# A change to a kernel

A Trainium2 kernel in raw Bass. Each change is traced through the code before it is run; then its result is given, and at the end why.

## The kernel

This version passes the check below. Lines that stand in the diff are not repeated here, as marked.

~~~python
from contextlib import ExitStack
from itertools import accumulate
import concourse.bass as bass
from concourse import mybir
# ... lines 5 to 11 stand in the diff
COLUMNS = GATHERED + ONE_HOT
CH = 256
NCH = B // CH
TILES = CH // 128
GROUPS = CH // 4
FW = F + 1
KT = 8
KP = ROWS // KT
SPLIT = KP // 16 * 16
# ... lines 21 to 37 stand in the diff
TR_SLOTS = TILES * TR_HALF
PAIRS = (NO + 1) // 2
# ... lines 40 to 79 stand in the diff
    return i % ROW_RING, landed
def wait(eng, sem, value):
    if value > 0:
        eng.wait_ge(sem, value)
def dlrm_tower(nc, dense_t, ids_gather, ids_one_hot, tables, w1_dense, w1_z, w2, b2, w3, out):
    f32, f32r, i32 = mybir.dt.float32, mybir.dt.float32r, mybir.dt.int32
    ALU, ACT = mybir.AluOpType, mybir.ActivationFunctionType
    ctx = ExitStack()
    with ctx:
        def sb(name, shape, dt=f32):
            return ctx.enter_context(nc.sbuf_tensor(name, shape, dt))
        def banks(name, n):
            return [ctx.enter_context(nc.psum_tensor(f"{name}{i}", [128, 512], f32)) for i in range(n)]
        def sem(name):
            return ctx.enter_context(nc.semaphore(name))
        ident = sb("ident", [128, 128])
        first_row = sb("first_row", [128, 1])
        table_hi = sb("table_hi", [128, NO, KT, D], f32r)
        table_lo = sb("table_lo", [128, NO, KT, D], f32r)
        idx = sb("idx", [128, NCH * TILES * NG], i32)
        rows = sb("rows", [128, ROW_RING, TR_TABLES, D])
        idb = sb("idb", [128, ID_RING, 2, CH], i32)
        one_hot = sb("one_hot", [128, OH_RING, CH], f32r)
# ... lines 103 to 141 stand in the diff
        oh_used = sem("oh_used")
        t_done = sem("t_done")
        et_copied = sem("et_copied")
# ... lines 145 to 153 stand in the diff
        h1_hi_done = sem("h1_hi_done")
        h1_split = sem("h1_split")
        h2_sums = sem("h2_sums")
        h2_done = sem("h2_done")
        y_sums = sem("y_sums")
        y_copied = sem("y_copied")
        y_out = sem("y_out")
        waits_apart = sem("waits_apart")
        block = ctx.enter_context(nc.Block())
        def apart(eng):
            eng.sem_inc(waits_apart, 1)
        def et_tile(tile):
# ... lines 166 to 181 stand in the diff
                c, i = divmod(pair, PAIRS)
                before, half = divmod(pair - ID_RING, PAIRS)
                wait(sp, oh_ready, (before * NO + min(2 * half + 2, NO)) * KT)
                n = min(2, NO - 2 * i)
                src = ids_one_hot[c:c + 1, 2 * i:2 * i + n, :]
                sp.dma_start(idb[:, pair % ID_RING, 0:n, :], src.broadcast_to([128, n, CH]))\
                    .then_inc(idb_in[pair % ID_RING], 16)
            def load_dense(c):
                wait(sp, xt_copied, c - 1)
                wait(sp, x_split, c - 1)
                sp.dma_start(xt[c % 2][:, :], dense_t[:, c * CH:(c + 1) * CH]).then_inc(xt_in[c % 2], 16)
            first = TILES * NG
            sp.dma_start(idx[:, 0:first], ids_gather[:, 0:first]).then_inc(idx_in[0], 16)
            load_ids(0)
            for n, f in enumerate(ONE_HOT):
                if n >= STAGES:
                    sp.wait_ge(table_lo_done, n - STAGES + 1)
                src = tables[f].rearrange("(p k) d -> p k d", k=KT)
                sp.dma_start(table[n][0:SPLIT], src[0:SPLIT]).then_inc(table_in[n], 16)
# ... lines 201 to 226 stand in the diff
            nc.gpsimd.iota(first_row[:, :], [[0, 1]], base=0, channel_multiplier=KT,
                           allow_small_or_imprecise_dtypes=True).then_inc(consts, 1)
            pool.wait_ge(consts, 2)
            nc.gpsimd.affine_select(out=ident[:, :], in_=ident[:, :], compare_op=ALU.not_equal, fill=1.0,
                                    base=0, pattern=[[-1, 128]], channel_multiplier=1).then_inc(consts, 1)
            pool.wait_ge(idx_in[0], 16)
            for i in range(NCH * TR_SLOTS):
                if i == TR_SLOTS:
                    pool.wait_ge(idx_in[1], 16)
                wait(pool, t_done, i - ROW_RING + 1)
                apart(pool)
                tile, j = divmod(i, TR_HALF)
                for n in range(SIZES[j]):
                    k = FIELD_AT[j] + n
                    nc.gpsimd.indirect_dma_start(
# ... lines 242 to 247 stand in the diff
                act.wait_ge(table_in[n], 32)
                nc.scalar.copy(table_hi[0:KP, n], table[n][0:KP]).then_inc(table_hi_done, 1)
            for n in range(STAGES):
                table_hi_part(n)
            for kind, c, n in PLAN:
                if kind == "O" and n == 0:
                    wait(act, g_done, (c - 1) * G_BANKS + G_BANKS // 2)
                    if c == 1:
                        act.wait_ge(table_lo_done, NO)
# ... lines 257 to 269 stand in the diff
                    last.then_inc(et_copied, 1)
                if kind == "O" and c == 0 and n + STAGES < NO:
                    table_hi_part(n + STAGES)
# ... lines 273 to 279 stand in the diff
                    bank = n // 2
# ... lines 281 to 303 stand in the diff
                        nc.scalar.activation(h1_parts[0][:, 2 * half:2 * half + 2, :],
                                             m_ps[half][:, :].rearrange("p (m b) -> p m b", m=2), ACT.Relu)\
                            .then_inc(h1_hi_done, 1)
                if kind == "M":
                    act.wait_ge(h2_sums, c + 1)
                    wait(act, y_out, c * 16)
                    for m in range(2):
                        last = nc.scalar.activation(h2[:, m, :], m_ps[0][:, m * CH:(m + 1) * CH], ACT.Relu,
                                                    bias=b2s[:, m:m + 1])
                    last.then_inc(h2_done, 1)
                if kind == "Y":
                    act.wait_ge(y_sums, c + 1)
                    nc.scalar.copy(y, m_ps[1][0:1, 0:CH]).then_inc(y_copied, 1)
                    act.wait_ge(y_copied, c + 1)
                    act.dma_start(out[:, c * CH:(c + 1) * CH], y).then_inc(y_out, 16)
            act.wait_ge(y_out, NCH * 16)
        @block.vector
        def _(dve):
            for bank in g_ps:
                nc.vector.memset(bank[:, 0:G_GROUPS * F], 0.0).then_inc(g_cleared, 1)
            def split_parts(parts, src, hi_done, count, done):
                hi, lo = parts
                nc.vector.tensor_copy(hi, src).then_inc(hi_done, 1)
                dve.wait_ge(hi_done, count)
                nc.vector.tensor_tensor(lo, src, hi.bitcast(f32), ALU.subtract).then_inc(done, 1)
            def table_lo_part(n):
                dve.wait_ge(table_hi_done, n + 1)
                nc.vector.tensor_tensor(table_lo[0:KP, n], table[n][0:KP], table_hi[0:KP, n].bitcast(f32),
                                        ALU.subtract).then_inc(table_lo_done, 1)
            def build(unit):
                c, n = divmod(unit, NO)
                pair = c * PAIRS + n // 2
                if n % 2 == 0:
                    dve.wait_ge(idb_in[pair % ID_RING], (pair // ID_RING + 1) * 16)
                for k in range(KT):
                    at = unit * KT + k
                    wait(dve, oh_used, at - OH_RING + 1)
                    nc.vector.tensor_scalar(one_hot[0:KP, at % OH_RING, :], idb[0:KP, pair % ID_RING, n % 2, :],
                                            first_row[0:KP, 0:1], float(k), ALU.subtract, ALU.is_equal)\
# ... lines 343 to 384 stand in the diff
                        hi, lo = [t[:, 2 * half:2 * half + 2, :] for t in h1_parts]
                        nc.vector.scalar_tensor_tensor(lo, m_ps[half][:, :].rearrange("p (m b) -> p m b", m=2), 0.0,
                                                       hi.bitcast(f32), ALU.max, ALU.subtract).then_inc(h1_split, 1)
# ... lines 388 to 396 stand in the diff
                        rhs = zt_parts[b][:, k - 1, :] if k else x_parts[b][:, :]
                        last = nc.tensor.matmul(m_ps[m // 2][:, m % 2 * CH:(m % 2 + 1) * CH],
                                                w1_parts[a][:, k, m * 128:(m + 1) * 128], rhs,
                                                start=k == m % 2 == 0 and (a, b) == (0, 0),
                                                stop=k == KZ and m % 2 == 1 and (a, b) == (0, 1))
# ... lines 402 to 418 stand in the diff
                        for part in (table_hi, table_lo):
                            last = nc.tensor.matmul(ps[:, n % 2 * CH:(n % 2 + 1) * CH], part[0:KP, n, k, :],
                                                    one_hot[0:KP, at % OH_RING, :], start=k == 0 and part is table_hi,
                                                    stop=k == KT - 1 and part is table_lo)
                        last.then_inc(oh_used, 1)
                if kind == "G":
                    bank = n // 2
                    if c == 0 and n == 0:
                        pe.wait_ge(g_cleared, 2)
                    if n % (G_STEPS // 2) == 0:
                        slot = (n // (G_STEPS // 2) + 1) * TR_HALF - 1
                        pe.wait_ge(et_copied, max(EMPTIED["T", c, slot], EMPTIED["O", c, (NO - 1) // 2 * 2]) + 1)
                        pe.wait_ge(xt_copied, c + 1)
                    if n % 2 == 0:
                        wait(pe, g_copied, c * G_BANKS + bank - 1)
                    e = et_tile(TILES * c + n // (G_STEPS // 2))
# ... lines 435 to 468 stand in the diff
                    pe.wait_ge(x_split, c + 1)
                    wait(pe, h1_split, 2 * c)
# ... lines 471 to 477 stand in the diff
                        for k in range(4):
                            if m == 0 and k == 0:
                                pe.wait_ge(h1_split, 2 * c + 1)
                            if m == 0 and k == 2:
                                pe.wait_ge(h1_split, 2 * c + 2)
                            for a, b in ((0, 0), (1, 0), (0, 1)):
                                last = nc.tensor.matmul(m_ps[0][:, m * CH:(m + 1) * CH],
                                                        w2_parts[a][:, k, m * 128:(m + 1) * 128],
                                                        h1_parts[b][:, k, :],
                                                        start=k == 0 and (a, b) == (0, 0),
                                                        stop=k == 3 and (a, b) == (0, 1))
                    last.then_inc(h2_sums, 1)
                if kind == "Y":
                    pe.wait_ge(h2_done, c + 1)
                    for k in range(H2 // 128):
                        last = nc.tensor.matmul(m_ps[1][0:1, 0:CH], w3s[:, k:k + 1], h2[:, k, :],
                                                start=k == 0, stop=k == H2 // 128 - 1)
                    last.then_inc(y_sums, 1)
def kernel(**inputs):
    import numpy as np
    import concourse.bacc as bacc
    from concourse.bass_utils import run_bass_kernel_spmd
    nc = bacc.Bacc("TRN2", target_bir_lowering=False, num_devices=1)
    arrays = {}
    def give(name, a):
        a = np.ascontiguousarray(a)
# ... lines 504 to 516 stand in the diff
        give("ids_one_hot", one_hot),
        [give(f"tbl_{f}_in", np.asarray(inputs[f"tbl_{f}"])) for f in range(F)],
        give("w1_dense", np.concatenate([w1[:D], w1[D + F + NPAIR:]])),
        give("w1_z", w1_z),
        give("w2", np.asarray(inputs["W_top2"])),
        give("b2", np.asarray(inputs["b_top2"]).reshape(H2 // 128, 128).T),
        give("w3", np.asarray(inputs["W_top3"]).reshape(H2 // 128, 128).T),
    ]
    out = nc.dram_tensor("out", (1, B), mybir.dt.float32, kind="ExternalOutput").ap()
    dlrm_tower(nc, *args, out)
    r = run_bass_kernel_spmd(nc, [arrays], core_ids=[0])
    return r.results[0]["out"].reshape(B, 1)
~~~

## The check

Each version is built for the chip and then run in the instruction-level simulator with its race detector on. The run must end, and the outputs must be finite and agree with the reference within bounds. A version can fail by a data race, a semaphore race, a deadlock, NaN or inf, wrong values, a read of memory that it has not written, or a refusal by the build. The simulator fills memory that was never written with NaN and refuses most reads of bytes that still belong to an earlier tile.

## Change 1, to the kernel above

~~~diff
--- before.py
+++ after.py
@@ -5,7 +5,7 @@
 B, F, D = 2048, 26, 128
 H1, H2 = 512, 256
 NPAIR = F * (F - 1) // 2
-ONE_HOT = (1, 3, 4, 5, 6, 10, 12, 14, 16)
+ONE_HOT = (1, 3, 4, 5, 6, 10, 12, 14, 16, 17)
 ROWS = 1000
 GATHERED = tuple(f for f in range(F) if f not in ONE_HOT)
 NO, NG = len(ONE_HOT), len(GATHERED)
@@ -21,17 +21,18 @@
 TILE_W = 128 * FW
 ET_TILES = 3
 PHASE = [(step[0], int(step[1:])) for step in (
-    "T0 G4 G5 O5 T1 G6 G7 X0 O6 T2 A0 A1 O7 T3 A2 A3 O8 Z0 Z1 K0 T4 Z2 K1 "
-    "T5 G0 G1 K2 T6 G2 G3 T7 O0 T8 O1 M0 O2 T9 O3 Y0 O4").split()]
+    "T0 O5 G4 G5 O6 G6 G7 T1 X0 O7 D0 D1 O8 T2 Z0 D2 K0 O9 T3 D3 D4 D5 Z1 K1 G0 G1 T4 D6 O0 G2 G3 D7 O1 T5 D8 "
+    "O2 Z2 T6 K2 O3 T7 O4 M0 Y0").split()]
 AHEAD = 5
+LAST_SP, LAST_ACT, LAST_POOL = (0, 1), (2,), (3,)
 G_STEPS = 8
 def later(kind, n):
     if kind == "O" and n < AHEAD:
         return 1
-    return -1 if kind in "AZXKMY" or kind == "G" and n >= G_STEPS // 2 else 0
-PLAN = [(kind, p + later(kind, n), n) for p in range(-1, NCH + 1) for kind, n in PHASE
+    return -1 if kind in "DZXKMY" or kind == "G" and n >= G_STEPS // 2 else 0
+PLAN = [(kind, p + later(kind, n), n) for p in range(-1, NCH + 2) for kind, n in PHASE
         if 0 <= p + later(kind, n) < NCH]
-SIZES = (4, 4, 3, 3, 3)
+SIZES = (4, 4, 4, 4)
 FIELD_AT = list(accumulate(SIZES, initial=0))
 TR_TABLES = max(SIZES)
 TR_HALF = len(SIZES)
@@ -40,40 +41,36 @@
 G_BANKS = 4
 G_GROUPS = GROUPS // G_BANKS
 ID_RING = 2
-OH_RING = 16
+OH_RING = 12
 ROW_RING = 6
-STAGES = 4
+STAGES = 5
 def ends_pair(n):
     return n % 2 == 1 or n == NO - 1
 STARTED = [x for x in PLAN if x[0] == "T" or x[0] == "O" and x[2] % 2 == 0]
 SLOT = {x: i for i, x in enumerate(STARTED)}
 EMPTIED = {(kind, c, n - n % 2 if kind == "O" else n): i for i, (kind, c, n) in enumerate(
     x for x in PLAN if x[0] == "T" or x[0] == "O" and ends_pair(x[2]))}
-A_BANKS = -(-F // 8)
-PACKS = [(i // 8, (i, i + 2), i // 4 * 4 + 1 + i % 2) for i in range(F - 2) if i % 4 < 2] + \
-    [(A_BANKS - 1, (i,), i + 1) for i in (F - 2, F - 1)]
-PACK_AT = list(accumulate([len(cols) * (FW - f) for _, cols, f in PACKS], initial=0))
-KZ = -(-PACK_AT[-1] // 128)
+BLOCKS = ((6, 4, 0, 0), (14, 4, 0, 80), (10, 4, 1, 0), (0, 2, 1, 64), (22, 2, 1, 116), (24, 2, 1, 124),
+          (2, 2, 2, 0), (4, 2, 2, 48), (18, 4, 2, 92))
+KZ = 3
 ZW = KZ * 128
-A_USES = A_BANKS + KZ
-W_LOADS = 16 * (KZ + 5)
-W_READY = 3 + 2 * (1 + KZ)
+W_READY = 1 + 2 * (KZ + 2)
+BIAS_ROW = ZW - 1
+QUARTERS = 4
+ET_BANKS = 4
+LANDED = [16 * QUARTERS * sum(block[2] == part for block in BLOCKS) for part in range(KZ)]
 def z_inputs():
-    rows = []
-    for _, cols, f in PACKS:
-        for i in cols:
-            for j in range(f, FW):
+    rows = [-1] * ZW
+    for i0, n, part, at in BLOCKS:
+        for j in range(i0 + 1, FW):
+            for i in range(i0, i0 + n):
+                r = part * 128 + at + (j - i0 - 1) * n + i - i0
                 if j == F:
-                    rows.append(D + COLUMNS[i])
+                    rows[r] = D + COLUMNS[i]
                 elif j > i:
                     a, b = sorted((COLUMNS[i], COLUMNS[j]))
-                    rows.append(D + F + a * (F - 1) - a * (a - 1) // 2 + b - a - 1)
-                else:
-                    rows.append(-1)
-    return rows + [-1] * (ZW - len(rows))
-def a_use(c, i):
-    use = c * A_USES + i
-    return use % 2, use // 2 + 1
+                    rows[r] = D + F + a * (F - 1) - a * (a - 1) // 2 + b - a - 1
+    return rows
 def rows_use(c, n):
     i = c * TR_SLOTS + n
     landed = sum(16 * SIZES[j % TR_HALF] for j in range(i % ROW_RING, i + 1, ROW_RING))
@@ -103,39 +100,41 @@
         xt = [sb(f"xt{i}", [128, CH]) for i in range(2)]
         et = sb("et", [128, ET_TILES * TILE_W])
         gram = sb("gram", [128, GROUPS * F])
-        spare = et[:, (ET_TILES - 1) * TILE_W:]
-        staging = [spare[:, n * KT * D:(n + 1) * KT * D] for n in range(STAGES - 1)] + [gram[:, 0:KT * D]]
-        table = [staging[n % STAGES].rearrange("p (k d) -> p k d", k=KT) for n in range(NO)]
-        raw = [n for n in range(NO) if n % STAGES < STAGES - 1]
-        w2_raw = staging[raw[-2] % STAGES]
-        w1_late = staging[raw[-1] % STAGES]
-        w1_again = w1_late[:, 0:H1]
-        z = sb("z", [128, 4, ZW])
+        zt_raw = sb("zt_raw", [128, KZ, CH])
         x_parts = [sb(f"x_{part}", [128, CH], f32r) for part in ("hi", "lo")]
         zt_parts = [sb(f"zt_{part}", [128, KZ, CH], f32r) for part in ("hi", "lo")]
         h1_parts = [sb(f"h1_{part}", [128, H1 // 128, CH], f32r) for part in ("hi", "lo")]
         h2 = sb("h2", [128, H2 // 128, CH])
         y = h2[0:1, 0, :]
+        spare = et[:, (ET_TILES - 1) * TILE_W:]
+        raw = sb("raw", [128, 1024])
+        W = KT * D
+        staging = [spare[:, i * W:(i + 1) * W] for i in range(3)] + \
+            [raw[:, i * W:(i + 1) * W] for i in range(STAGES - 4)] + [gram[:, 0:W]]
+        table = [staging[n % STAGES].rearrange("p (k d) -> p k d", k=KT) for n in range(NO)]
+        flat_h2, flat_z = [t[:, :, :].rearrange("p a b -> p (a b)") for t in (h2, zt_raw)]
+        w1_raw = [flat_h2, flat_z[:, 0:H1], raw[:, 0:H1], spare[:, W:W + H1]]
+        w1_again = raw[:, H1:2 * H1]
+        w2_raw = spare[:, 0:W]
         w1_parts = [sb(f"w1_{part}", [128, 1 + KZ, H1], f32r) for part in ("hi", "lo")]
-        flat_z = z[:, :, :].rearrange("p a b -> p (a b)")
-        w1_raw = [flat_z[:, i * H1:(i + 1) * H1] for i in range(KZ)] + [w1_late[:, H1:2 * H1]]
         w2_parts = [sb(f"w2_{part}", [128, H1 // 128, H2], f32r) for part in ("hi", "lo")]
         w3s = sb("w3s", [128, H2 // 128])
         b2s = sb("b2s", [128, H2 // 128])
-        et_ps = banks("et_ps", 2)
+        et_ps = banks("et_ps", ET_BANKS)
         g_ps = banks("g_ps", 2)
-        a_ps = banks("a_ps", 2)
         m_ps = banks("m_ps", 2)
         idx_in = [sem(f"idx_in{i}") for i in range(2)]
         idb_in = [sem(f"idb_in{i}") for i in range(ID_RING)]
         table_in = [sem(f"table_in{n}") for n in range(NO)]
         xt_in = [sem(f"xt_in{i}") for i in range(2)]
-        w_in = sem("w_in")
+        w_in = [sem(f"w_in{i}") for i in range(KZ + 3)]
         consts = sem("consts")
         table_hi_done = sem("table_hi_done")
         table_lo_done = sem("table_lo_done")
         w_ready = sem("w_ready")
-        z_cleared = sem("z_cleared")
+        one_set = sem("one_set")
+        z_in = [sem(f"z_in{n}") for n in range(KZ)]
+        z_in_late = [sem(f"z_in_late{n}") for n in range(KZ)]
         g_cleared = sem("g_cleared")
         rows_in = [sem(f"rows_in{j}") for j in range(ROW_RING)]
         oh_ready = sem("oh_ready")
@@ -145,9 +144,8 @@
         xt_copied = sem("xt_copied")
         g_done = sem("g_done")
         g_copied = sem("g_copied")
-        a_done = sem("a_done")
-        a_free = [sem(f"a_free{i}") for i in range(2)]
         zt_hi_done = sem("zt_hi_done")
+        zt_split = sem("zt_split")
         x_hi_done = sem("x_hi_done")
         x_split = sem("x_split")
         h1_sums = sem("h1_sums")
@@ -166,16 +164,16 @@
             return et[:, tile % ET_TILES * TILE_W:(tile % ET_TILES + 1) * TILE_W]
         def et_fields(tile, f, n):
             return et_tile(tile).rearrange("d (b f) -> d f b", f=FW)[:, f:f + n, :]
-        def z_pieces(n, a_bank):
-            for at, (bank, cols, f) in zip(PACK_AT, PACKS):
-                if bank == n:
-                    half = cols[0] % 2 * GROUPS
-                    i = cols[0] % 8 // 2
-                    dst = z[0:GROUPS, :, at:at + len(cols) * (FW - f)]
-                    src = a_bank[half:half + GROUPS, :].rearrange("g (i q f) -> g i q f", i=4, q=4)
-                    yield dst.rearrange("g q (i f) -> g i q f", i=len(cols)), src[:, i:i + len(cols), :, f:FW]
-        def by_act(c, n):
-            return c == NCH - 1 and n % 2 == 1
+        def move_block(eng, c, n, quarters, landed=z_in):
+            i0, width, part, at = BLOCKS[n]
+            for q in quarters:
+                src = gram[32 * q + i0 + 1:32 * q + FW, i0 * GROUPS:(i0 + width) * GROUPS]
+                dst = zt_raw[at:at + width * (F - i0), part, q * GROUPS:(q + 1) * GROUPS]
+                eng.dma_start(dst, src.rearrange("j (i g) -> j i g", i=width)).then_inc(landed[part], 16)
+        def await_gram(eng, c):
+            eng.wait_ge(g_copied, (c + 1) * G_BANKS)
+            eng.wait_ge(one_set, 1)
+            wait(eng, zt_split, c * KZ)
         @block.sync
         def _(sp):
             def load_ids(pair):
@@ -201,26 +199,33 @@
                 sp.dma_start(table[n][SPLIT:KP], src[SPLIT:KP]).then_inc(table_in[n], 16)
                 if n == 1:
                     load_ids(1)
-                if n == 2:
+                if n == 4:
                     load_dense(0)
-                if n >= STAGES and n % 2 == 1:
-                    load_ids(n // 2)
+                if n in (5, 7, NO - 1):
+                    load_ids({5: 2, 7: 3}.get(n, PAIRS - 1))
+            loaded = PAIRS
             sp.dma_start(idx[:, first:], ids_gather[:, first:]).then_inc(idx_in[1], 16)
             load_dense(1)
+            sp.wait_ge(table_lo_done, 9)
+            sp.dma_start(w1_raw[0], w1_dense[0:D, :]).then_inc(w_in[0], 16)
+            sp.dma_start(w1_again, w1_dense[D:, :]).then_inc(w_in[0], 16)
             for k in range(KZ):
-                src = w1_z[(k - 1) * 128:k * 128, :] if k else w1_dense[0:D, :]
-                sp.dma_start(w1_raw[k], src).then_inc(w_in, 16)
-            sp.dma_start(b2s[:, :], b2).then_inc(w_in, 16)
-            sp.dma_start(w3s[:, :], w3).then_inc(w_in, 16)
-            sp.wait_ge(table_lo_done, NO)
+                sp.dma_start(w1_raw[1 + k], w1_z[k * 128:(k + 1) * 128, :]).then_inc(w_in[1 + k], 16)
             sp.dma_start(w2_raw.rearrange("p (k n) -> p k n", n=H2), w2.rearrange("(k p) n -> p k n", p=128))\
-                .then_inc(w_in, 16)
-            sp.dma_start(w1_again, w1_dense[D:, :]).then_inc(w_in, 16)
-            sp.dma_start(w1_raw[KZ], w1_z[(KZ - 1) * 128:, :]).then_inc(w_in, 16)
-            for pair in range(NO // 2, NCH * PAIRS):
-                load_ids(pair)
-                if pair % PAIRS == 0 and pair // PAIRS >= 2:
-                    load_dense(pair // PAIRS)
+                .then_inc(w_in[KZ + 1], 16)
+            sp.dma_start(b2s[:, :], b2).then_inc(w_in[KZ + 2], 16)
+            sp.dma_start(w3s[:, :], w3).then_inc(w_in[KZ + 2], 16)
+            for kind, c, n in PLAN:
+                if kind == "O" and ends_pair(n):
+                    pair = c * PAIRS + n // 2 + ID_RING
+                    if loaded <= pair < NCH * PAIRS:
+                        load_ids(pair)
+                        if pair % PAIRS == 0 and pair // PAIRS >= 2:
+                            load_dense(pair // PAIRS)
+                if kind == "D":
+                    if n == 0:
+                        await_gram(sp, c)
+                    move_block(sp, c, n, range(QUARTERS) if c < NCH - 1 else LAST_SP)
         @block.gpsimd
         def _(pool):
             nc.gpsimd.memset(ident[:, :], 0.0).then_inc(consts, 1)
@@ -242,6 +247,10 @@
                         out=rows[:, i % ROW_RING, n, :], out_offset=None, in_=tables[GATHERED[k]],
                         in_offset=bass.IndirectOffsetOnAxis(idx[:, tile * NG + k:tile * NG + k + 1], 0))\
                         .then_inc(rows_in[i % ROW_RING], 16)
+            if LAST_POOL:
+                await_gram(pool, NCH - 1)
+                for n in range(len(BLOCKS)):
+                    move_block(pool, NCH - 1, n, LAST_POOL, z_in_late)
         @block.scalar
         def _(act):
             def table_hi_part(n):
@@ -257,13 +266,13 @@
                         act.wait_ge(w_ready, W_READY)
                     act.wait_ge(xt_in[c % 2], (c // 2 + 1) * 16)
                     for t in range(TILES):
-                        last = nc.scalar.copy(et_fields(TILES * c + t, F, 1)[:, 0, :],
-                                              xt[c % 2][:, t * 128:(t + 1) * 128])
+                        last = nc.scalar.copy(et_fields(TILES * c + t, F, 1)[:, 0, :].rearrange("d (q g) -> d q g", q=4),
+                                              xt[c % 2][:, :].rearrange("d (q t g) -> d t q g", q=4, t=TILES)[:, t])
                     last.then_inc(xt_copied, 1)
                 if kind == "O" and ends_pair(n):
                     act.wait_ge(oh_used, (c * NO + n + 1) * KT)
                     held = n % 2 + 1
-                    src = et_ps[SLOT["O", c, n - n % 2] % 2][:, 0:held * CH]\
+                    src = et_ps[SLOT["O", c, n - n % 2] % ET_BANKS][:, 0:held * CH]\
                         .rearrange("d (f t b) -> d t f b", f=held, t=TILES)
                     for t in range(TILES):
                         last = nc.scalar.copy(et_fields(TILES * c + t, NG + n - n % 2, held), src[:, t])
@@ -273,7 +282,7 @@
                 if kind == "T":
                     act.wait_ge(t_done, c * TR_SLOTS + n + 1)
                     tile, j = divmod(c * TR_SLOTS + n, TR_HALF)
-                    src = et_ps[SLOT["T", c, n] % 2][:, 0:SIZES[j] * 128]
+                    src = et_ps[SLOT["T", c, n] % ET_BANKS][:, 0:SIZES[j] * 128]
                     nc.scalar.copy(et_fields(tile, FIELD_AT[j], SIZES[j]),
                                    src.rearrange("d (f b) -> d f b", f=SIZES[j])).then_inc(et_copied, 1)
                 if kind == "G" and n % 2 == 1:
@@ -281,23 +290,31 @@
                     act.wait_ge(g_done, c * G_BANKS + bank + 1)
                     if c == 0 and n == 1:
                         act.wait_ge(table_lo_done, NO)
+                    if c > 0 and n == 1:
+                        for part in range(KZ):
+                            act.wait_ge(z_in[part], c * LANDED[part])
                     dst = gram[:, :].rearrange("p (f g) -> p g f", f=F)[:, bank * G_GROUPS:(bank + 1) * G_GROUPS, :]
                     src = g_ps[bank % 2][:, 0:G_GROUPS * F].rearrange("p (g f) -> p g f", f=F)
                     nc.scalar.copy(dst, src).then_inc(g_copied, 1)
-                if kind == "A" and by_act(c, n):
-                    bank, use = a_use(c, n)
-                    act.wait_ge(a_done, c * A_USES + n + 1)
-                    for dst, src in z_pieces(n, a_ps[bank]):
-                        last = nc.scalar.copy(dst, src)
-                    last.then_inc(a_free[bank], 1)
+                if kind == "D" and c == NCH - 1 and LAST_ACT:
+                    if n == 0:
+                        await_gram(act, c)
+                    move_block(act, c, n, LAST_ACT)
                 if kind == "Z":
-                    act.wait_ge(a_done, c * A_USES + A_BANKS + n + 1)
-                    src = a_ps[a_use(c, A_BANKS + n)[0]][:, 0:CH].rearrange("z (q g) -> z q g", q=4)
-                    nc.scalar.copy(zt_parts[0][:, n, :].rearrange("z (g q) -> z q g", q=4), src)\
-                        .then_inc(zt_hi_done, 1)
+                    if c == NCH - 1 and LAST_POOL:
+                        late = LANDED[n] * len(LAST_POOL) // QUARTERS
+                        act.wait_ge(z_in_late[n], late)
+                        act.wait_ge(z_in[n], (c + 1) * LANDED[n] - late)
+                    else:
+                        act.wait_ge(z_in[n], (c + 1) * LANDED[n])
+                    if c == 0:
+                        act.wait_ge(w_ready, W_READY)
+                    wait(act, h1_sums, 2 * c)
+                    nc.scalar.copy(zt_parts[0][:, n, :], zt_raw[:, n, :]).then_inc(zt_hi_done, 1)
                 if kind == "K" and n == KZ - 1:
                     if c == 0:
-                        act.wait_ge(w_in, W_LOADS)
+                        act.wait_ge(w_ready, W_READY)
+                        act.wait_ge(w_in[KZ + 2], 32)
                     wait(act, h2_sums, c)
                     for half in range(2):
                         act.wait_ge(h1_sums, 2 * c + half + 1)
@@ -343,42 +360,36 @@
                         .then_inc(oh_ready, 1)
                 if unit + 1 < NO:
                     table_lo_part(unit + 1)
-            def split_weights():
-                dve.wait_ge(w_in, W_LOADS)
-                split_parts([t[:, :, :] for t in w2_parts], w2_raw.rearrange("p (k n) -> p k n", n=H2),
-                            w_ready, 1, w_ready)
-                nc.vector.tensor_tensor(w1_raw[0], w1_raw[0], w1_again, ALU.add).then_inc(w_ready, 1)
-                dve.wait_ge(w_ready, 3)
-                for k in range(1 + KZ):
-                    split_parts([t[:, k, :] for t in w1_parts], w1_raw[k], w_ready, 2 * k + 4, w_ready)
-                dve.wait_ge(w_ready, W_READY)
-                nc.vector.memset(z[0:GROUPS, :, PACK_AT[-1]:ZW], 0.0).then_inc(z_cleared, 1)
-                dve.wait_ge(z_cleared, 1)
-                nc.vector.memset(z[0:GROUPS, :, PACK_AT[-1]:PACK_AT[-1] + 1], 1.0).then_inc(z_cleared, 1)
+            def split_weights(k):
+                if k == 0:
+                    dve.wait_ge(w_in[0], 32)
+                    nc.vector.tensor_tensor(w1_raw[0], w1_raw[0], w1_again, ALU.add).then_inc(w_ready, 1)
+                    dve.wait_ge(w_ready, 1)
+                else:
+                    dve.wait_ge(w_in[k], 16)
+                if k <= KZ:
+                    split_parts([t[:, k, :] for t in w1_parts], w1_raw[k], w_ready, 2 * k + 2, w_ready)
+                else:
+                    split_parts([t[:, :, :] for t in w2_parts], w2_raw.rearrange("p (k n) -> p k n", n=H2),
+                                w_ready, 2 * k + 2, w_ready)
+            nc.vector.memset(zt_raw[96:128, KZ - 1, :], 1.0).then_inc(one_set, 1)
             dve.wait_ge(consts, 3)
             table_lo_part(0)
             build(0)
             for kind, c, n in PLAN:
                 if kind == "O" and c * NO + n + 1 < NCH * NO:
                     build(c * NO + n + 1)
-                if kind == "G" and c == 0 and n == G_STEPS // 2 - 1:
-                    split_weights()
-                if kind == "G" and n == G_STEPS // 2:
+                if kind == "G" and c == 0 and n < 4:
+                    for k in ((0, 1), (2,), (3,), (4,))[n]:
+                        split_weights(k)
+                if kind == "G" and n == 7:
                     wait(dve, h1_sums, 2 * c)
                     dve.wait_ge(xt_in[c % 2], (c // 2 + 1) * 16)
                     split_parts([t[:, :] for t in x_parts], xt[c % 2][:, :], x_hi_done, c + 1, x_split)
-                if kind == "A" and not by_act(c, n):
-                    bank, use = a_use(c, n)
-                    dve.wait_ge(a_done, c * A_USES + n + 1)
-                    for dst, src in z_pieces(n, a_ps[bank]):
-                        last = nc.vector.tensor_copy(dst, src)
-                    last.then_inc(a_free[bank], 1)
                 if kind == "Z":
-                    bank, use = a_use(c, A_BANKS + n)
                     dve.wait_ge(zt_hi_done, c * KZ + n + 1)
-                    hi, lo = [t[:, n, :].rearrange("z (g q) -> z q g", q=4) for t in zt_parts]
-                    nc.vector.tensor_tensor(lo, a_ps[bank][:, 0:CH].rearrange("z (q g) -> z q g", q=4),
-                                            hi.bitcast(f32), ALU.subtract).then_inc(a_free[bank], 1)
+                    nc.vector.tensor_tensor(zt_parts[1][:, n, :], zt_raw[:, n, :], zt_parts[0][:, n, :].bitcast(f32),
+                                            ALU.subtract).then_inc(zt_split, 1)
                 if kind == "K" and n == KZ - 1:
                     for half in range(2):
                         dve.wait_ge(h1_hi_done, 2 * c + half + 1)
@@ -388,9 +399,6 @@
         @block.tensor
         def _(pe):
             pe.wait_ge(consts, 3)
-            def wait_a(c, i):
-                bank, use = a_use(c, i)
-                pe.wait_ge(a_free[bank], use)
             def first_layer(c, k):
                 for m in range(4):
                     for a, b in ((0, 0), (1, 0), (0, 1)):
@@ -402,17 +410,17 @@
                     if k == KZ and m % 2 == 1:
                         last.then_inc(h1_sums, 1)
             for kind, c, n in PLAN:
-                if (kind == "T" or kind == "O" and n % 2 == 0) and SLOT[kind, c, n] >= 2:
-                    pe.wait_ge(et_copied, EMPTIED[STARTED[SLOT[kind, c, n] - 2]] + 1)
+                if (kind == "T" or kind == "O" and n % 2 == 0) and SLOT[kind, c, n] >= ET_BANKS:
+                    pe.wait_ge(et_copied, EMPTIED[STARTED[SLOT[kind, c, n] - ET_BANKS]] + 1)
                 if kind == "T":
                     place, landed = rows_use(c, n)
-                    ps = et_ps[SLOT["T", c, n] % 2]
+                    ps = et_ps[SLOT["T", c, n] % ET_BANKS]
                     pe.wait_ge(rows_in[place], landed)
                     for k in range(SIZES[n % TR_HALF]):
                         last = nc.tensor.transpose(ps[:, k * 128:(k + 1) * 128], rows[:, place, k, :], ident[:, :])
                     last.then_inc(t_done, 1)
                 if kind == "O":
-                    ps = et_ps[SLOT["O", c, n - n % 2] % 2]
+                    ps = et_ps[SLOT["O", c, n - n % 2] % ET_BANKS]
                     for k in range(KT):
                         at = (c * NO + n) * KT + k
                         pe.wait_ge(oh_ready, at + 1)
@@ -435,34 +443,11 @@
                     for i in range(GROUPS // G_STEPS):
                         grp = n * GROUPS // G_STEPS + i
                         for q in range(4):
-                            at, col = (4 * grp + q) % 128 * FW, grp % G_GROUPS * F
+                            at, col = (32 * q + grp % 32) * FW, grp % G_GROUPS * F
                             last = nc.tensor.matmul(g_ps[bank % 2][32 * q:32 * q + FW, col:col + F], e[:, at:at + FW],
                                                     e[:, at:at + F], start=True, stop=True)
                     if n % 2 == 1:
                         last.then_inc(g_done, 1)
-                if kind == "A":
-                    if n == 0:
-                        pe.wait_ge(g_copied, (c + 1) * G_BANKS)
-                    if c * A_USES + n >= 2:
-                        wait_a(c, n - 2)
-                    a_bank = a_ps[a_use(c, n)[0]]
-                    apart(pe)
-                    for i in range(8 * n, min(8 * n + 8, F), 2):
-                        last = nc.tensor.transpose(a_bank[:, i % 8 * 64:i % 8 * 64 + 128],
-                                                   gram[:, i * GROUPS:(i + 2) * GROUPS], ident[:, :])
-                    last.then_inc(a_done, 1)
-                if kind == "Z":
-                    pe.wait_ge(z_cleared, 2)
-                    if n == 0:
-                        wait_a(c, A_BANKS - 1)
-                    wait_a(c, A_BANKS + n - 2)
-                    apart(pe)
-                    a_bank = a_ps[a_use(c, A_BANKS + n)[0]]
-                    for q in range(4):
-                        last = nc.tensor.transpose(a_bank[:, q * GROUPS:(q + 1) * GROUPS],
-                                                   z[0:GROUPS, q, n * 128:(n + 1) * 128],
-                                                   ident[0:GROUPS, 0:GROUPS])
-                    last.then_inc(a_done, 1)
                 if kind == "X":
                     if c == 0:
                         pe.wait_ge(w_ready, W_READY)
@@ -471,7 +456,7 @@
                     wait(pe, y_copied, c)
                     first_layer(c, 0)
                 if kind == "K":
-                    wait_a(c, A_BANKS + n)
+                    pe.wait_ge(zt_split, c * KZ + n + 1)
                     first_layer(c, n + 1)
                 if kind == "M":
                     for m in range(2):
@@ -504,13 +489,14 @@
         arrays[name] = a
         return nc.dram_tensor(name, a.shape, mybir.dt.from_np(a.dtype), kind="ExternalInput").ap()
     ids = np.asarray(inputs["ids"])
-    gather = ids[:, list(GATHERED)].reshape(NCH * TILES, 128, NG).transpose(1, 0, 2).reshape(128, NCH * TILES * NG)
-    one_hot = ids[:, list(ONE_HOT)].reshape(NCH, CH, NO).transpose(0, 2, 1)
+    gather = ids[:, list(GATHERED)].reshape(NCH, QUARTERS, TILES, 32, NG).transpose(1, 3, 0, 2, 4)\
+        .reshape(128, NCH * TILES * NG)
+    one_hot = ids[:, list(ONE_HOT)].reshape(NCH, QUARTERS, TILES, 32, NO).transpose(0, 4, 2, 1, 3).reshape(NCH, NO, CH)
     w1 = np.asarray(inputs["W_top1"])
     z_rows = np.array(z_inputs())
     w1_z = np.zeros((ZW, H1), w1.dtype)
     w1_z[z_rows >= 0] = w1[z_rows[z_rows >= 0]]
-    w1_z[PACK_AT[-1]] = np.asarray(inputs["b_top1"])
+    w1_z[BIAS_ROW] = np.asarray(inputs["b_top1"])
     args = [
         give("dense_t", np.asarray(inputs["r_dense_features"]).T),
         give("ids_gather", gather),
~~~

### Trace

1. The diff in order:
   - `ONE_HOT` gains 17, so NO=10, NG=16, PAIRS=5.
   - A new `PHASE` with `D` steps; `SIZES` is four 4s (TR_SLOTS=8); `OH_RING` is 12, `STAGES` is 5.
   - `BLOCKS`, `KZ=3`, `LANDED` and `BIAS_ROW` replace the packs.
   - SBUF: `z` goes, `zt_raw` and `raw` come, and the staging views move. PSUM: `et_ps` has 4 banks, `a_ps` goes. Semaphores: `w_in` becomes a list; `one_set`, `z_in`, `z_in_late`, `zt_split` are new.
   - `move_block` DMAs `gram` to `zt_raw` on SP, and on ACT and Pool for the last chunk.
   - Weight loads and splits, Z and K waits, sample order in `at`, dense copy and ids all change.

2. Space. Per partition: ident and first_row 516, tables 81920, idx 1024, rows 12288, idb 4096, one_hot 12288, xt 2048, et 41472, gram 6656, zt_raw 3072, x 2048, zt 6144, h1 8192, h2 2048, raw 4096, w1 16384, w2 8192, w3s and b2s 16. The sum is 212500. The Trainium skill's SBUF page leaves 224−16=208 KiB, 212992 bytes. It fits with a few hundred bytes left; small padding of three tiny tensors adds under 100. PSUM: 4+2+2=8 banks exactly.

3. Do the blocks tile the 384 rows? Part 0: 4·20=80, then 4·12=48, ending at 128. Part 1: 64, 52 (to 116), 8 (to 124), 4 (to 128). Part 2: 48, 44 (to 92), 32 (to 124). Rows 124..127 keep the 1.0 of `memset(zt_raw[96:128, KZ-1, :]`. Row 383 is the bias; rows 380..382 have zero weights. Columns 0..25 each occur once. Cells with j<=i carry finite gram values against zero weight.

4. DMA shape. Source `[26-i0, w, 64]` read in order j, i, g; destination `[w*(26-i0), 64]`, row `(j-i0-1)*w+i-i0`, as in `z_inputs`. Only dim 0 of each side steps partitions. The two sides differ in rank but agree in count and order; the Trainium skill does not say that ranks must match. This stays a small build risk.

5. Sample order. `at` takes tile position 32q+grp%32, with t=grp//32. Ids place sample 64q+32t+g there, and the dense copy's `(q t g)` view does too. `zt_raw` column q·64+grp is therefore the sample itself, matching `x_parts`. The values agree.

6. Staging. Tables 5, 6, 7 use spare parts 0..2 (3072 of 3456 floats), 8 uses `raw`, 9 uses `gram`. Weight loads wait `table_lo_done` 9, so tables 0..8 are consumed, and none of them touches `gram`. `flat_z[:, 0:H1]` ends at column 512, while the memset starts at 512. ACT's first gram write waits `table_lo_done` NO.

7. `w_ready`: the add gives 1; for k, hi gives 2k+2 and lo 2k+3; k=4 ends at 11=`W_READY`. `w_in[0]` and `w_in[5]` are waited at the full 32. Can D of chunk 0 overwrite weights still in `zt_raw`? SP waits `g_copied` 4. ACT produces that at G7, after its `w_ready` 11 wait at O0 of chunk 1. Ordered.

8. Startup. `load_ids(2)` at table 5 needs `oh_ready` 16, from build(1) at DVE's O0, which needs `oh_used` 4. PE supplies it from table 0. `load_ids(3)` needs 32, built at O2; `load_ids(4)` needs 48, built at O4. Table 9 needs `table_lo_done` 5, given by build(3). ACT's hi parts for 5..9 follow these. No cycle.

9. ET banks. Starts per phase: T0 O6 T1 O8 T2 T3 T4 O0 T5 O2 T6 T7 O4. Four starts back, the holder is always finished: O8 ends at O9 before T3 and O0; O4 ends at O5 before O6, and its reuser is O8. Disjoint columns keep O4's data when O5 starts.

10. Possible deadlock: ACT at G1 of chunk p waits `z_in[part]` for chunk p−1, while D6..D8 come later in PLAN. SP reaches D8 past O1's `load_ids`, which needs O1's one-hots. DVE builds those at O0, needing four k steps of PE's O0. PE gets there with K1 (fed by Z1, before G1), T4, and O8's bank, emptied at O9. ACT's G1 is not in that chain, so D8 issues.

11. ACT at O0 of chunk p+1 waits `g_done` 4p+2, now before G2 and G3 in PLAN. PE's O0 needs O8's bank; G2 needs `g_copied` 4p, already reached. In phase 0 ACT also waits `w_ready` 11; DVE reaches G3 after build(11), whose ids pair 5 SP loaded at O7. Both release. That `g_done` also covers reuse of tile 2p+3's slot.

12. `zt_raw` and gram reuse. Moves of chunk c wait `zt_split` 3c, after DVE read it and after ACT's hi copy. Gram overwrite waits c·`LANDED` (128, 256, 192), totals equal to all issued increments, so no partial count can pass. Last chunk: SP two quarters plus ACT one give 0.75·`LANDED`; Pool gives 32, 64, 48 on `z_in_late`, exactly `late`. Pool itself waits gram, `one_set` and `zt_split` first.

13. `zt_parts`: ACT waits `h1_sums` 2c before rewriting, and DVE's lo follows `zt_hi_done`. PE's K waits `zt_split` 3c+n+1. `x_parts` rewriting at G7 waits 2c also. b2s and w3s: ACT waits `w_in[5]` 32, and PE gets it through `h2_done`. The DVE subtract has both inputs starting at partition 0.

14. Other engines' DMAs: `load_dense` at O7 of chunk c asks `xt_copied` and `x_split` c; both were reached by G7 of c−1. Ids pair 5c+2+n//2 follows its slot's builds.

15. Weighing: no fault is met. The riskiest new access is the gram to `zt_raw` move against the next gram copy, closed by `act.wait_ge(z_in[part], c * LANDED[part])`. Residual doubt lies in the few hundred spare bytes, the unequal DMA ranks, and whether table 17 has 1000 rows. The version is expected to pass.

Verdict before the run: it passes the check (chance of passing: 77 in 100).

### Result

The version passed the check.

## Why change 1 passed

A near version deadlocked:

~~~text
DeadlockException: Deadlock detected!
simulate(): machine quiescent with 25 timeline(s) still parked — deadlock:
  core 0 I-1421: parked on SemWait { wait: SyncWait { sync_type: semaphore, id: 113, ant_name: Some("table_in9"), wait_mode: sem_ge_imm, wait_value: Some(32), wait_reg: None }, receive_overhead_ns: 8 }
  core 0 I-2131: parked on SemWait { wait: SyncWait { sync_type: semaphore, id: 123, ant_name: Some("table_hi_done"), wait_mode: sem_ge_imm, wait_value: Some(10), wait_reg: None }, receive_overhead_ns: 7 }
[cut]
~~~

From that version to this one (the hunks that bear on the fault; 5 others are left out):

~~~diff
--- before.py
+++ after.py
@@ -201,10 +202,10 @@
                 if n == 4:
                     load_dense(0)
-                if n >= STAGES - 1:
-                    load_ids(n - STAGES + 3)
-            loaded = NO - STAGES + 3
+                if n in (5, 7, NO - 1):
+                    load_ids({5: 2, 7: 3}.get(n, PAIRS - 1))
+            loaded = PAIRS
             sp.dma_start(idx[:, first:], ids_gather[:, first:]).then_inc(idx_in[1], 16)
             load_dense(1)
-            sp.wait_ge(table_lo_done, 7)
+            sp.wait_ge(table_lo_done, 9)
             sp.dma_start(w1_raw[0], w1_dense[0:D, :]).then_inc(w_in[0], 16)
             sp.dma_start(w1_again, w1_dense[D:, :]).then_inc(w_in[0], 16)
~~~

The place most easily broken is the startup loop on SP, where loads of one-hot ids sit between loads of tables. `load_ids(pair)` waits on `oh_ready`, and DVE raises that only after earlier tables have arrived.

The near version called `load_ids(n - STAGES + 3)` for each n from 4. At n=8 that is pair 6, so `divmod(4, 5)` gives half 4 and the wait is `oh_ready` 80, all ten units. The last eight increments come from build(9). DVE first runs `table_lo_part(9)` at the end of build(8), waiting `table_hi_done` 10. ACT's tenth copy waits `table_in9` 32, and SP would issue those two DMAs only at n=9, behind its own wait. The message shows both `table_in9` at 32 and `table_hi_done` at 10. SP's own wait is in the cut part, so its place in the cycle is read from the code.

Here `if n in (5, 7, NO - 1)` loads pairs 2, 3 and 4, waiting 16, 32 and 48. The last comes after table 9's DMAs. Pairs from `loaded = PAIRS` on are issued in the PLAN loop, after every table load. The rule, from the code and the message: a queue that waits in order must not wait for work that needs its own later DMA.

On a chip. No chip run of this version is shown, and a pass in the simulator leaves that open.

The trace in hindsight. The forecast was right. Step 8 decided it: waits of 16, 32 and 48, supplied by build(1), build(3) and build(5), with table 9 needing only `table_lo_done` 5. Recounted, these hold. The pass settles for this build the few hundred spare bytes of step 2, the unequal DMA ranks of step 4, and the row count of table 17, which step 15 left as a doubt because the table's shape is not printed. Step 10's chain for D8 and step 12's totals of 128, 256 and 192 also recount correctly.

To carry over. When a change adds a table or moves prefetches inside an in-order DMA issue loop, compute each prefetch's wait value and check that the work raising it needs no DMA issued later in that same loop.
